# A change to a kernel

A Trainium2 kernel in raw Bass. Each change is traced through the code before it is run; then its result is given, and at the end why.

## The inputs

The reference program's inputs, by name, type and shape:

~~~text
L0_attn_hidden_states: float32 [16, 512, 256]
L0_attn_qkv_w: float32 [768, 256]
L0_attn_q_norm_w: float32 [256]
L0_attn_k_norm_w: float32 [256]
L0_attn_lr_proj_w: float32 [12, 256]
L0_attn_lr_proj_b: float32 [12]
L0_attn_w0: float32 [4, 128, 64]
L0_attn_w1: float32 [4, 64, 128]
L0_attn_w2: float32 [4, 128, 64]
L0_ffn_centroids: float32 [16, 256]
L0_ffn_expert_biases: float32 [16]
L0_ffn_Wr: float32 [16, 256, 256]
L0_ffn_br: float32 [16, 256]
L0_ffn_Ws: float32 [2, 256, 256]
L0_ffn_bs: float32 [2, 256]
L1_attn_gamma: float32 [256]
L1_attn_w_qkv: float32 [256, 3072]
L1_attn_w_out: float32 [1024, 256]
L1_ffn_weight: float32 [256, 256]
L1_ffn_alpha: float32 [1]
L1_ffn_bias: float32 [256]
~~~

## The kernel

This version passes the check below. Parts that the changes do not touch are left out, as marked.

~~~python
from contextlib import ExitStack
import concourse.bass as bass
from concourse import mybir
F32 = mybir.dt.float32
F32R = mybir.dt.float32r
ALU = mybir.AluOpType
ACT = mybir.ActivationFunctionType
AX = mybir.AxisListType
P = 128
D = 256
KD = D // P
NE = 16
NS = 2
FH, FD, FM = 4, 64, 128
H, DH = 16, 64
S = 512
TB = S // P
HP = H // 2
U = 2
GU = TB // U
TOP = 2
class Step:
    def __init__(self, reg, scale, const):
        self.reg, self.scale, self.const = reg, scale, const
# ... lines 25 to 31 left out
    def times(self, per, k=0):
        base = per * self.const + k
        return base if self.reg is None else self.reg * (self.scale * per) + base
def after(eng, sem, per, step, k):
    value = step.times(per, k)
# ... lines 37 to 47 left out
class Kept:
    def __init__(self, nc, ctx, tiles):
        def sb(name, shape, dt=F32):
            return ctx.enter_context(nc.sbuf_tensor(name, shape, dt))
# ... lines 52 to 54 left out
        self.alpha_bc = sb("alpha_bc", [P, 1])
class Sorted:
    def __init__(self, nc, ctx, tiles):
        def sb(name, shape, dt=F32):
            return ctx.enter_context(nc.sbuf_tensor(name, shape, dt))
# ... lines 60 to 64 left out
def need(eng, sem, per, n, k):
    if per * n + k > 0 and n >= 0:
        eng.wait_ge(sem, per * n + k)
def route(nc, io, rows, part, region, jobs, kept, order, raw, raw_in):
    x_dram = io["x"].rearrange("(g t p) d -> g p t d", t=TB, p=P)
    GN = x_dram.shape[0]
    NU = GN * GU
    XR, XN, XT = 3, 5, 7
    spare = rows.shape[0] - NE * region
    with ExitStack() as ctx:
        def sb(name, shape, dt=F32):
            return ctx.enter_context(nc.sbuf_tensor(f"{name}_a", shape, dt))
        def sem(name):
            return ctx.enter_context(nc.semaphore(f"{name}_a"))
        def bank(name, n=1):
            return ctx.enter_context(nc.psum_tensor(f"{name}_a", [P, n, 512], F32))
# ... lines 81 to 99 left out
        before = sb("before", [P, P], F32R)
# ... lines 101 to 103 left out
        power = sb("power", [P, 2, 12])
        eps = sb("eps", [P, 8])
# ... lines 106 to 113 left out
        stats = sb("stats", [P, 2, TB, 6])
        mv = sb("mv", [P, 2, TB, 2])
        rstd = sb("rstd", [P, 2, 3, TB])
# ... lines 117 to 127 left out
        acc = sb("acc", [P, 2, U, D])
# ... lines 129 to 145 left out
        psB = bank("psB")
        psC = bank("psC")
        small_in = [sem(f"small_in{i}") for i in range(8)]
        x_in = [sem(f"x_in{i}") for i in range(XR)]
        stored = [sem(f"stored{i}") for i in range(2)]
        sent = [sem(f"sent{i}") for i in range(XN)]
        (const_in, const_pool, const_dve, split_act, split_dve, tern_dve, tern_pe, ln_dve, ln_pool, ln_act, t_pe,
         t_act, t_dve, r_pe, r_act, r_dve, z_pool, zs_dve, zq_dve, q_pe, q_act, q_dve, g_pe, g_act, g_dve, g_pool, b_pe, b_act,
         rt_dve, rt_act, c_pe, tb_dve, tb_in, ends_in) = map(sem, (
# ... lines 155 to 168 left out
        def _(sp):
            def load_x(g):
                if g < GN:
# ... lines 172 to 186 left out
            sp.dma_start(kept.alpha_bc[:], io["alpha"].partition_broadcast(P)).then_inc(const_in, 16)
            sp.wait_ge(const_pool, POOL_CONST)
# ... lines 189 to 195 stand in the diff
                if v % 2 == 0 and v >= -4:
                    load_x((v + 4) // 2 + XR)
# ... lines 198 to 201 left out
                if v == NU:
# ... lines 203 to 206 left out
            for r in range(XN):
                sp.wait_ge(sent[r], 16 * TOP * TB * len(range(r, GN, XN)))
            for e in range(NE):
                at = sp.value_load(ends_u[0:1, e:e + 1], min_val=0, max_val=NE * region - P)
                sp.dma_start(rows[bass.ds(at, P), :], zeros[:]).then_inc(ends_in, 16)
            sp.wait_ge(ends_in, 16 * (NE + spare // P))
            sp.wait_ge(tb_in, 32)
            for r in range(2):
                sp.wait_ge(stored[r], 16 * (NU // 2))
        @block.gpsimd
        def _(g):
            own = [0]
            def const(ins):
                ins.then_inc(const_pool, 1)
# ... lines 221 to 247 left out
            def hidden_low(u, p):
                c = 2 * u + p
                need(g, g_act, 2, c, 2)
                g.tensor_tensor(hd[1][:, u % 2, p], th[:, c % 2], hd[0][:, u % 2, p].bitcast(F32),
                                ALU.subtract).then_inc(g_pool, 1)
            def scatter(v, which):
                q, first = (v - 1) // 2, TB * ((v - 1) % 2)
                if 0 <= q < GN:
                    need(g, rt_dve, ROUTE, q, ROUTE)
                    for i in which:
                        t, k = (first + i) // TOP, (first + i) % TOP
                        n = q * TB + t
                        g.indirect_dma_start(out=rows[:, :], out_offset=bass.IndirectOffsetOnAxis(
                            ap=kept.place[:, k, n:n + 1], axis=0), in_=xn[:, q % XN, t], in_offset=None).then_inc(sent[q % XN], 16)
            for v in steps:
                f2 = v + 2
                if 0 <= f2 < NU:
                    need(g, zs_dve, 1, f2, 1)
                    need(g, zq_dve, 3, f2 - 4, 1)
                    g.tensor_tensor(sums[:, f2 % 4, :, FH:FH + 1], sums[:, f2 % 4, :, FH:FH + 1], eps[:, 4:4 + U].unsqueeze(2),
                                    ALU.add).then_inc(z_pool, 1)
# ... lines 269 to 285 stand in the diff
        @block.scalar
        def _(a):
            a.wait_ge(small_in[IN_Q], 16)
            a.activation(wq[0][:], raw_q[:], ACT.Copy).then_inc(split_act, 1)
            def rest_of_weights():
                for w, source, i in ((w0, raw_0, IN_0), (w2, raw_2, IN_2)):
                    a.wait_ge(small_in[i], 16)
                    a.activation(w[0][:], source[:], ACT.Copy).then_inc(split_act, 1)
                a.wait_ge(small_in[IN_1], 16)
                a.activation(w1[0][:], raw_1[:], ACT.Copy, scale=0.5).then_inc(split_act, 1)
                a.wait_ge(tern_dve, 4)
                a.activation(wshare[0][:], mean_s[:], ACT.Copy).then_inc(split_act, 1)
                a.wait_ge(tern_dve, 6)
                a.wait_ge(const_pool, POOL_CONST)
                a.activation(bshare[0:1, :], mean_b[:], ACT.Copy).then_inc(split_act, 1)
            def hidden_tanh(u, p):
# ... lines 302 to 305 left out
                a.activation(th[:, c % 2], psG[:, :, 0:U * P], ACT.Tanh, scale=0.5).then_inc(g_act, 1)
            def hidden_high(u, p):
                c = 2 * u + p
                need(a, g_dve, 2, c, 2)
                need(a, b_pe, 1, u - 2, 1)
                a.activation(hd[0][:, u % 2, p], th[:, c % 2], ACT.Copy).then_inc(g_act, 1)
            for v in steps:
                f1, f3, f4 = v + 1, v + 3, v + 4
                if 0 <= v < NU:
                    hidden_tanh(v, 0)
                if 0 <= f4 < NU:
                    need(a, t_pe, 1, f4, 1)
                    need(a, b_pe, 1, f4 - XT, 1)
# ... lines 319 to 324 stand in the diff
                    need(a, r_act, 3, f3 - 2, 2)
                    for t in range(U):
                        a.activation(junk[:, f3 % 2, t], psR[:, t, 0:D], ACT.Square, scale=float(D) ** -0.5,
                                     accum_out=sums[:, f3 % 4, t, FH:FH + 1]).then_inc(r_act, 1)
                if 0 <= v < NU:
                    hidden_tanh(v, 1)
                if 0 <= f3 < NU:
# ... lines 332 to 334 left out
                if 0 <= f1 < NU:
                    need(a, q_pe, 1, f1, 1)
                    need(a, g_pe, 2, f1 - 2, 2)
# ... lines 338 to 351 stand in the diff
                        need(a, t_pe, 1, GU * (g - XN) + GU - 1, 1)
                    for t in range(TB):
                        a.activation(xn[:, g % XN, t], x[:, g % XR, t], ACT.Identity, bias=rstd[:, g % 2, 2, t:t + 1],
                                     scale=rstd[:, g % 2, 1, t:t + 1]).then_inc(ln_act, 1)
                q = (v + 2) // 2
                if v % 2 == 0 and 0 <= q < GN:
# ... lines 358 to 362 left out
        def _(v_):
            v = v_
            own = [0]
            def chain(ins):
                ins.then_inc(tern_dve, 1)
                own[0] += 1
                v.wait_ge(tern_dve, own[0])
            def rest_of_weights():
# ... lines 371 to 382 left out
                v.scalar_tensor_tensor(out=w1[1][:], in0=raw_1[:], scalar=0.5, in1=w1[0][:].bitcast(F32),
                                       op0=ALU.mult, op1=ALU.subtract).then_inc(split_dve, 1)
# ... lines 385 to 398 left out
            def hidden_product(u, p):
                c = 2 * u + p
                need(v, g_act, 2, c, 1)
                v.scalar_tensor_tensor(out=th[:, c % 2], in0=th[:, c % 2], scalar=1.0, in1=psG[:, :, 0:U * P],
                                       op0=ALU.add, op1=ALU.mult).then_inc(g_dve, 1)
                need(v, g_dve, 2, c, 1)
                v.tensor_tensor(th[:, c % 2], th[:, c % 2], psG[:, :, U * P:2 * U * P], ALU.mult).then_inc(g_dve, 1)
            def route_op(q, k, ins):
                ins.then_inc(rt_dve, 1)
# ... lines 408 to 447 left out
            def tables(ins):
                ins.then_inc(tb_dve, 1)
                last[0] += 1
                v.wait_ge(tb_dve, last[0])
            def make_tables():
# ... lines 453 to 463 left out
                v.tensor_reduce(jobs_f[:, 0], upto[:, 0], AX.X, ALU.add).then_inc(tb_dve, 1)
                v.tensor_tensor(upto[:, 1], upto[:, 0], in_tiles(tiles_f[:, 0], 2), ALU.mult).then_inc(tb_dve, 1)
# ... lines 466 to 471 left out
                v.scalar_tensor_tensor(out=jobs_u[:, 1], in0=jobs_f[:, 1], scalar=-float(P), in1=jobs_f[:, 2],
                                       op0=ALU.mult, op1=ALU.add).then_inc(tb_dve, 1)
            for s in steps:
# ... lines 475 to 481 left out
                if 0 <= f1 < NU:
                    need(v, z_pool, 2, f1, 2)
                    root = roots[:, f1 % 4]
                    v.scalar_tensor_tensor(out=qs[:, f1 % 4, 0], in0=root[:, :, FH:FH + 1].to_broadcast([P, U, FH]),
                                           scalar=1e-5, in1=root[:, :, 0:FH], op0=ALU.mult, op1=ALU.add).then_inc(zq_dve, 1)
                    need(v, zq_dve, 3, f1, 1)
                    v.reciprocal(qs[:, f1 % 4, 1], qs[:, f1 % 4, 0]).then_inc(zq_dve, 1)
                    need(v, zq_dve, 3, f1, 2)
                    need(v, q_pe, 1, f1 - 2, 1)
                    v.tensor_tensor(qn[:, f1 % 2].rearrange("p t (h d) -> p (t h) d", h=FH),
                                    qw[:, f1 % 3].rearrange("p t (h d) -> p (t h) d", h=FH),
                                    qs[:, f1 % 4, 1].rearrange("p t h -> p (t h)").unsqueeze(2).to_broadcast([P, U * FH, FD]),
                                    ALU.mult).then_inc(zq_dve, 1)
                if 0 <= f3 < NU:
# ... lines 496 to 498 left out
                    at = f3 % GU * U
                    v.tensor_tensor(qw[:, f3 % 3], psR[:, :, 0:D], in_tiles(qw_bc[:], U), ALU.mult).then_inc(r_dve, 1)
                    v.tensor_tensor(score[:, f3 // GU % 2, at:at + U], psR[:, :, D:D + NE], in_tiles(ebias_bc[:], U),
                                    ALU.add).then_inc(r_dve, 1)
                if s % 2 == 1 and 0 <= (s + 1) // 2 < GN:
                    choose((s + 1) // 2)
                if s % 2 == 0 and 0 <= s // 2 < GN:
# ... lines 506 to 511 stand in the diff
                                    ALU.add).then_inc(zs_dve, 1)
                if 0 <= f1 < NU:
                    need(v, q_act, 1, f1, 1)
                    v.tensor_tensor(qt[1][:, f1 % 2].rearrange("p a b c -> p (a b c)"), psQ[:, 0],
                                    qt[0][:, f1 % 2].rearrange("p a b c -> p (a b c)").bitcast(F32), ALU.subtract).then_inc(q_dve, 1)
                if s % 2 == 0 and 0 <= (s + 6) // 2 < GN:
                    g = (s + 6) // 2
                    v.wait_ge(x_in[g % XR], 16 * (g // XR + 1))
                    for t in range(TB):
                        v.bn_stats(stats[:, g % 2, t], x[:, g % XR, t]).then_inc(ln_dve, 1)
                    need(v, ln_dve, 9, g, 4)
                    need(v, ln_pool, 2, g - 2, 1)
                    for t in range(TB):
                        v.bn_aggr(mv[:, g % 2, t], stats[:, g % 2, t]).then_inc(ln_dve, 1)
                q = (s + 2) // 2
                if s % 2 == 0 and 0 <= q < GN:
# ... lines 528 to 538 stand in the diff
                                   (order.pick[:], masks[:, 0]), (rank_up[:], counts_i[:, 0:NE]),
                                   (ebase[:], counts_i[:, NE:2 * NE]), (jcol[:], counts_i[:, 2 * NE:2 * NE + 4])):
# ... lines 541 to 550 left out
                if s == NU - 1:
                    make_tables()
        @block.tensor
        def _(pe):
# ... lines 555 to 574 left out
            for v in steps:
# ... lines 576 to 578 left out
                if 0 <= f4 < NU:
                    g = f4 // GU
                    at = f4 % GU * U
# ... lines 582 to 601 left out
                if 0 <= f1 < NU:
                    need(pe, zq_dve, 3, f1, 3)
                    need(pe, q_dve, 1, f1 - 1, 1)
                    for p in range(FH // 2):
                        for t in range(U):
                            at = (p * U + t) * P
# ... lines 608 to 647 left out
def experts(nc, io, rows, results, region, jobs, early, kept, order, raw, raw_in):
    with ExitStack() as ctx:
        def sb(name, shape, dt=F32):
            return ctx.enter_context(nc.sbuf_tensor(f"{name}_e", shape, dt))
        def sem(name):
            return ctx.enter_context(nc.semaphore(f"{name}_e"))
        def bank(name, n=1):
            return ctx.enter_context(nc.psum_tensor(f"{name}_e", [P, n, 512], F32))
# ... lines 656 to 665 left out
        psY = bank("psY", 3)
# ... lines 667 to 755 left out
        def _(pe):
            def turn(n):
                if n < PAIRS:
# ... lines 759 to 762 left out
                    for t in range(U):
                        j = n * U + t
                        for k in range(KD):
                            at = (t * KD + k) * P
# ... lines 767 to 770 left out
            for n in range(PAIRS):
# ... lines 772 to 778 left out
                for t in range(U):
                    j = n * U + t
                    at = pe.value_load(order.table[0:1, j:j + 1], min_val=0, max_val=(NE - 1) * D)
# ... lines 782 to 790 left out
def phase_b(nc, io, xT_hi, xT_lo, base_dram, results, part_dram, early, kept):
    B = base_dram.shape[0]
    NH = B * H
# ... lines 794 to 797 left out
    with ExitStack() as ctx:
        def sb(name, shape, dt=F32):
            return ctx.enter_context(nc.sbuf_tensor(f"{name}_b", shape, dt))
        def sem(name):
            return ctx.enter_context(nc.semaphore(f"{name}_b"))
        inverse_dram = nc.dram_tensor("inverse_dram", [2, 2, S], F32, kind="Internal").ap()
        def bank(name, n=1):
            return ctx.enter_context(nc.psum_tensor(f"{name}_b", [P, n, 512], F32))
# ... lines 806 to 813 left out
        vals = [sb("vals_hi", [P, TB, H, DH + 1], F32R), sb("vals_lo", [P, TB, H, DH], F32R)]
# ... lines 815 to 820 left out
        acc = sb("acc", [P, TB, D])
# ... lines 822 to 825 left out
        fsum = sb("fsum", [P, 3, D])
        fx = sb("fx", [P, D])
        fy = sb("fy", [P, 2, TOP, D])
        fr = sb("fr", [P, D])
        ft = [sb(f"ft_{p}", [P, KD, P], F32R) for p in ("hi", "lo")]
# ... lines 831 to 837 stand in the diff
        psX = bank("psX")
        psY = bank("psY")
        w_in = [early.k_in] + [sem(f"w_in{i}") for i in range(1, 8)]
        (w_act, w_dve, ready, const_dve, kq_pe, kq_act, kq_dve, dup_k, dup_q, sn_pe, mx_dve, mt_pe, mr_dve,
         st_pe, exp_act, ph_act, ph_dve, pl_pool, pv_pe, nm_act, nm_dve, nm_pool, inv_out, inv_in, ot_act, ot_pool, v_pe, v_act, v_dve, o_pe, o_dve) = map(sem, (
             "w_act", "w_dve", "ready", "const_dve", "kq_pe", "kq_act", "kq_dve", "dup_k", "dup_q", "sn_pe",
             "mx_dve", "mt_pe", "mr_dve", "st_pe", "exp_act", "ph_act", "ph_dve", "pl_pool", "pv_pe", "nm_act", "nm_dve", "nm_pool", "inv_out", "inv_in", "ot_act",
             "ot_pool", "v_pe", "v_act", "v_dve", "o_pe", "o_dve"))
        spread_in = [sem(f"spread_in{j}") for j in range(2)]
        base_in = [sem(f"base_in{j}") for j in range(TB // U)]
        out_st = [sem(f"out_st{j}") for j in range(TB // U)]
# ... lines 849 to 857 stand in the diff
        wqkv_v = io["w_qkv"].rearrange("(k p) n -> p k n", p=P)
        for which, half in ((1, 0), (0, 0), (2, 0), (2, 1), (1, 1), (0, 1)):
            first = which * H * DH + half * S
# ... lines 861 to 867 left out
        STAGES = [flat(outs[:]), flat(pf[:, 0]), flat(pf[:, 1]), flat(inverse[:]), flat(acc[:])]
        def staged(c):
            return STAGES[c % len(STAGES)].rearrange("p (a b) -> p a b", a=chunks[c][0].shape[1])
        def value_slots(part, t, half):
# ... lines 872 to 893 stand in the diff
        def pair_at(g, d):
            return Step(g.reg, HP, (g.const + d) // 2)
        def unit(g):
            kind, d, number = UNITS[g.const % H]
            b = batch(g, d)
            if kind == "F" and number == 0 and b.const == B:
                return kind, b, number
            return (kind, b, number) if b.within(0, B) else None
        def former(g):
            for d in range(1, H):
                if unit(g + -d) is not None:
                    return unit(g + -d)
# ... lines 906 to 909 left out
        def q_unit(g):
            p = pair_at(g, 2)
            return p if g.const % 2 == 0 and p.within(0, NP) else None
        block = ctx.enter_context(nc.Block())
        def for_steps(eng, step):
            for g in range(-22, NH + 11):
                step(Step(None, H, g))
        @block.sync
        def _(sp):
            def load_weights(c):
                sp.dma_start(staged(c), chunks[c][0]).then_inc(w_in[c], 16)
# ... lines 921 to 923 left out
            def load_base(b, j):
                after(sp, out_st[j], 16, b + -1, 16)
                sp.wait_ge(base_out[b.const % 2], 16 * TB * (b.const // 2 + 1))
                sp.dma_start(acc[:, U * j:U * j + U], base_dram[b.const, :, U * j:U * j + U, :]).then_inc(base_in[j], 16)
            def fetch(g):
                if g.const % H in LOADS:
                    n = ahead(g, LOADS[g.const % H])
                    if n is not None:
# ... lines 932 to 938 stand in the diff
                u = unit(g + -1)
                if u is None or u[0] != "F":
                    return
                n = TB * u[1].const + u[2]
                if n < NT:
                    at = slice(n % TB * P, (n % TB + 1) * P)
                    need(sp, f_act, 1, n, 1)
                    sp.dma_start(xT_hi[n // TB, :, :, at], ft[0][:].bitcast(F32)).then_inc(ft_out, 16)
                    need(sp, f_dve, 1, n, 1)
                    sp.dma_start(xT_lo[n // TB, :, :, at], ft[1][:].bitcast(F32)).then_inc(ft_out, 16)
                if n > 0:
                    m = n - 1
                    need(sp, fb_dve, 1, m, 1)
                    sp.dma_start(base_dram[m // TB, :, m % TB, :], fsum[:, m % 3]).then_inc(base_out[m // TB % 2], 16)
            def spread_sums(g):
                m = g + -1
                if m.within(0, NH):
# ... lines 956 to 962 left out
            def step(g):
# ... lines 964 to 975 left out
                if g.const % H == 12 and batch(g, 1).within(0, B):
                    after(sp, kq_pe, 2, pair_at(g, 2), 2)
                    sp.wait_ge(ft_out, 32 * TB * (batch(g, 1).const + 1))
# ... lines 979 to 1002 left out
                if b is not None:
                    after(sp, o_dve, OS, b, OS // 2 + j + 1)
                    sp.dma_start(out_dram[b.const, j], acc[:, U * j:U * j + U]).then_inc(out_st[j], 16)
                b, j = last_unit(g + -1)
                if b is not None and (b + 1).within(0, B):
                    load_base(b + 1, j)
                fetch(g)
            sp.dma_start(fbias_bc[:], io["fbias"].partition_broadcast(P)).then_inc(bias_in, 16)
# ... lines 1011 to 1014 left out
        def _(pool):
            identity = otf[:, 0:P]
# ... lines 1017 to 1025 stand in the diff
            def step(g):
                def low(c):
                    if c == 0:
# ... lines 1029 to 1031 left out
                    pool.tensor_tensor(pp[1][:, c], pf[:, c], pp[0][:, c].bitcast(F32), ALU.subtract).then_inc(pl_pool, 1)
                if g.const % H in GATHERS:
# ... lines 1034 to 1051 stand in the diff
                    pool.tensor_tensor(ot[1][:, p.slot(HP)], otf[:], ot[0][:, p.slot(HP)].bitcast(F32),
                                       ALU.subtract).then_inc(ot_pool, 1)
                if g.within(0, NH):
                    low(0)
                p = pair_at(g, -4)
                if g.const % 2 == 0 and p.within(0, NP):
                    after(pool, inv_in, 32, p, 32)
                    after(pool, nm_act, 4, p, 4)
                    after(pool, ot_pool, 1, p + -1, 1)
# ... lines 1061 to 1066 stand in the diff
            def split_high(c):
                src, (hi, lo), scaled = chunks[c]
# ... lines 1069 to 1071 left out
                if scaled:
                    for k in range(KD):
                        a.activation(hi[:, k], staged(c)[:, k], ACT.Copy, scale=gamma1[:, k:k + 1]).then_inc(w_act, 1)
                else:
                    a.activation(hi, staged(c), ACT.Copy).then_inc(w_act, KD)
            def step(g):
# ... lines 1078 to 1081 left out
                def high():
                    after(a, exp_act, 2, g, 1)
                    after(a, pv_pe, 2, g + -1, 1)
                    a.activation(pp[0][:, 0], pf[:, 0], ACT.Copy).then_inc(ph_act, 1)
                def values_high():
                    if unit(g) is not None and unit(g)[0] == "V":
                        kind, b, number = unit(g)
                        half, t = number // TB, number % TB
                        after(a, v_pe, 8, b, number + 1)
                        after(a, pv_pe, 2, Step(b.reg, H, (b.const - 1) * H + half * 8 + 7), 2)
                        if number == 0 and b.reg is None and b.const == 0:
                            a.wait_ge(ready, READY)
                        a.activation(value_slots(0, t, half), value_heads(psY[:, 0]), ACT.Copy).then_inc(v_act, 1)
                here, p = g.within(0, NH), q_unit(g)
                if g.reg is None and g.const == 0:
                    a.wait_ge(w_dve, KD * len(chunks))
                n = tile_at(g, 0)
# ... lines 1099 to 1106 stand in the diff
                        if n > 0:
                            a.wait_ge(ft_out, 32 * n)
                        a.activation(ft[0][:].rearrange("p a b -> p (a b)"), psY[:, 0, 0:D], ACT.Copy).then_inc(f_act, 1)
                def part(dst, j, scale):
                    a.activation(dst[0:DH, 2 * p.slot(2) + j], psX[j * DH:(j + 1) * DH, 0], ACT.Copy,
                                 scale=scale).then_inc(kq_act, 1)
                if p is not None:
# ... lines 1114 to 1116 left out
                    part(kA, 1, 1.0)
                if here:
# ... lines 1119 to 1124 stand in the diff
                    mine, other = slice(j * DH, (j + 1) * DH), slice((1 - j) * DH, (1 - j) * DH + 1)
                    values, total = slice(0, DH), slice(DH, DH + 1)
                    after(a, pv_pe, 2, m, 2)
                    after(a, nm_pool, 1, q + -2, 1)
                    a.activation(inverse[other, r], psV[total, m.slot(2)], ACT.Copy).then_inc(nm_act, 1)
                    a.activation(outs[mine, r], psV[values, m.slot(2)], ACT.Copy).then_inc(nm_act, 1)
                if p is not None:
# ... lines 1132 to 1135 left out
                if g.const % 2 == 0 and done.within(0, NP):
                    after(a, nm_pool, 1, done, 1)
                    if done.slot(HP) < HP // 2:
                        after(a, o_pe, OS, batch(g + -4, -1), OS // 2)
                    else:
# ... lines 1141 to 1147 stand in the diff
            for_steps(a, step)
        @block.vector
        def _(v):
            v.memset(kB[DH:DH + TB].bitcast(F32), 1.0).then_inc(const_dve, 1)
            v.wait_ge(gamma_in, 16 * KD)
            v.tensor_scalar(gamma1[:], gamma1[:], 1.0, None, ALU.add).then_inc(const_dve, 1)
            v.wait_ge(const_dve, 2)
            def split_low(c):
                src, (hi, lo), scaled = chunks[c]
                if scaled:
                    for k in range(KD):
                        v.wait_ge(w_act, KD * c + k + 1)
                        v.scalar_tensor_tensor(out=lo[:, k], in0=staged(c)[:, k], scalar=gamma1[:, k:k + 1],
                                               in1=hi[:, k].bitcast(F32), op0=ALU.mult,
# ... lines 1162 to 1165 left out
            def step(g):
                p = q_unit(g)
                def low(dst, hi, j, k, scale):
                    slot = 2 * p.slot(2) + j
                    after(v, kq_act, 4, p, k)
                    v.scalar_tensor_tensor(out=dst(slot), in0=psX[j * DH:(j + 1) * DH, 0], scalar=scale,
                                           in1=hi[0:DH, slot].bitcast(F32), op0=ALU.mult,
                                           op1=ALU.subtract).then_inc(kq_dve, 1)
                if p is not None:
# ... lines 1175 to 1181 left out
                if n.within(0, NH):
                    maximum(0)
                if n.within(0, NH):
                    maximum(1)
                if g.within(0, NH):
# ... lines 1187 to 1207 stand in the diff
                        after(v, mt_pe, 1, n, 1)
                        v.tensor_tensor(qB[DH:DH + TB, n.slot(4)].rearrange("r (t p) -> r t p", t=TB),
                                        psN[0:TB, 0, 0:P].unsqueeze(1).to_broadcast([TB, TB, P]),
                                        own_tile[:].unsqueeze(2).to_broadcast([TB, TB, P]), ALU.mult).then_inc(mr_dve, 1)
                def q_low(j):
                    if p is not None:
# ... lines 1214 to 1218 left out
                if unit(g) is not None:
                    kind, b, number = unit(g)
                    if kind == "V":
                        half, t = number // TB, number % TB
                        after(v, v_act, 8, b, number + 1)
                        v.tensor_tensor(value_slots(1, t, half), value_heads(psY[:, 0]),
                                        value_slots(0, t, half).bitcast(F32), ALU.subtract).then_inc(v_dve, 1)
                    elif kind == "O":
# ... lines 1227 to 1232 left out
                        here = acc[:, U * j:U * j + U]
                        v.tensor_tensor(here, psY[:, 0].rearrange("p (t n) -> p t n", t=U), here, ALU.add).then_inc(o_dve, 1)
                    else:
                        k = TB * b.const + number
                        if k < NT:
                            need(v, f_act, 1, k, 1)
                        else:
                            need(v, f_pe, 1, k, 1)
# ... lines 1241 to 1247 stand in the diff
                            if k > 0:
# ... lines 1249 to 1283 stand in the diff
            v.wait_ge(ready, READY)
            v.tensor_copy(ident[:], otf[:, 0:P]).then_inc(const_dve, 1)
            for_steps(v, step)
        @block.tensor
        def _(pe):
# ... lines 1289 to 1293 left out
            pe.wait_ge(ready, READY)
# ... lines 1295 to 1299 left out
            def kq(g, p, which):
                if p is None:
# ... lines 1302 to 1439 left out
def two_layers(nc, **io):
    N = io["x"].shape[0]
    B = N // S
# ... lines 1443 to 1450 left out
    base = nc.dram_tensor("base_dram", [B, P, TB, D], F32, kind="Internal").ap()
    with ExitStack() as ctx:
        early = Early(nc, ctx)
        kept = Kept(nc, ctx, N // P)
# ... lines 1455 to 1483 left out
def kernel(**inputs):
# ... lines 1485 to 1490 left out
    for name, value in lay_out(inputs).items():
        value = np.ascontiguousarray(value)
# ... lines 1493 to 1498 left out
~~~

## The check

Each version is built for the chip and then run in the instruction-level simulator with its race detector on. The run must end, and the outputs must be finite and agree with the reference within bounds. A version can fail by a data race, a semaphore race, a deadlock, NaN or inf, wrong values, a read of memory that it has not written, or a refusal by the build. The simulator fills memory that was never written with NaN and refuses most reads of bytes that still belong to an earlier tile.

## Change 1, to the kernel above

~~~diff
--- before.py
+++ after.py
@@ -189,7 +189,7 @@
             for i in range(spare // P):
                 sp.dma_start(rows[NE * region + i * P:NE * region + (i + 1) * P, :], zeros[:]).then_inc(ends_in, 16)
             for v in steps:
-                u = v - 1
+                u = v - 2
                 if 0 <= u < NU:
                     need(sp, b_act, 1, u, 1)
                     sp.dma_start(part[u], acc[:, u % 2]).then_inc(stored[u % 2], 16)
@@ -269,17 +269,17 @@
                     need(g, z_pool, 2, f2, 1)
                     g.tensor_tensor(roots[:, f2 % 4].rearrange("p a b -> p (a b)"), sums[:, f2 % 4].rearrange("p a b -> p (a b)"),
                                     power[:, 1, 0:U * (FH + 1)], ALU.pow).then_inc(z_pool, 1)
-                scatter(v, (0, 1))
-                if 0 <= v < NU:
-                    hidden_low(v, 0)
-                scatter(v, (2,))
-                if v % 2 == 0 and 0 <= (v + 6) // 2 < GN:
-                    a = (v + 6) // 2
+                if v % 2 == 1 and 0 <= (v + 5) // 2 < GN:
+                    a = (v + 5) // 2
                     need(g, ln_dve, 9, a, 8)
                     need(g, ln_act, TB, a - 2, TB)
                     g.tensor_tensor(rstd[:, a % 2, 0], mv[:, a % 2, :, 1], eps[:, 0:TB], ALU.add).then_inc(ln_pool, 1)
                     need(g, ln_pool, 2, a, 1)
                     g.tensor_tensor(rstd[:, a % 2, 1], rstd[:, a % 2, 0], power[:, 0, 0:TB], ALU.pow).then_inc(ln_pool, 1)
+                scatter(v, (0, 1))
+                if 0 <= v < NU:
+                    hidden_low(v, 0)
+                scatter(v, (2,))
                 scatter(v, (3,))
                 if 0 <= v < NU:
                     hidden_low(v, 1)
@@ -319,6 +319,12 @@
                     a.activation(xt[0][:, f4 % XT].rearrange("p a b c -> p (a b c)"), psT[:, 0], ACT.Copy).then_inc(t_act, 1)
                 if 0 <= v < NU:
                     hidden_high(v, 0)
+                u = v - 2
+                if 0 <= u < NU:
+                    need(a, b_pe, 1, u, 1)
+                    if u >= 2:
+                        a.wait_ge(stored[u % 2], 16 * (u // 2))
+                    a.activation(acc[:, u % 2].rearrange("p a b -> p (a b)"), psB[:, 0], ACT.Copy).then_inc(b_act, 1)
                 if 0 <= f3 < NU:
                     need(a, r_pe, 1, f3, 1)
                     need(a, z_pool, 2, f3 - 4, 2)
@@ -338,14 +344,8 @@
                     a.activation(qt[0][:, f1 % 2].rearrange("p a b c -> p (a b c)"), psQ[:, 0], ACT.Copy).then_inc(q_act, 1)
                 if 0 <= v < NU:
                     hidden_high(v, 1)
-                u = v - 1
-                if 0 <= u < NU:
-                    need(a, b_pe, 1, u, 1)
-                    if u >= 2:
-                        a.wait_ge(stored[u % 2], 16 * (u // 2))
-                    a.activation(acc[:, u % 2].rearrange("p a b -> p (a b)"), psB[:, 0], ACT.Copy).then_inc(b_act, 1)
-                if v % 2 == 0 and 0 <= (v + 6) // 2 < GN:
-                    g = (v + 6) // 2
+                if v % 2 == 1 and 0 <= (v + 5) // 2 < GN:
+                    g = (v + 5) // 2
                     need(a, ln_dve, 9, g, 9)
                     if g >= XN:
                         a.wait_ge(sent[g % XN], 16 * TOP * TB * (g // XN))
@@ -506,6 +506,11 @@
                     settle_places(s // 2)
                 if 0 <= s < NU:
                     hidden_product(s, 1)
+                if s % 2 == 1 and 0 <= (s + 5) // 2 < GN:
+                    g = (s + 5) // 2
+                    need(v, ln_pool, 2, g, 2)
+                    v.scalar_tensor_tensor(out=rstd[:, g % 2, 2], in0=mv[:, g % 2, :, 0], scalar=-1.0, in1=rstd[:, g % 2, 1],
+                                           op0=ALU.mult, op1=ALU.mult).then_inc(ln_dve, 1)
                 if 0 <= f3 < NU:
                     need(v, r_act, 3, f3, 3)
                     v.tensor_reduce(sums[:, f3 % 4, :, 0:FH], z2[:, f3 % 2].rearrange("p t (h d) -> p t h d", h=FH), AX.X,
@@ -528,11 +533,6 @@
                     highest(q)
                 if s % 2 == 1 and 0 <= (s + 1) // 2 < GN:
                     choose_second((s + 1) // 2)
-                if s % 2 == 0 and 0 <= (s + 6) // 2 < GN:
-                    g = (s + 6) // 2
-                    need(v, ln_pool, 2, g, 2)
-                    v.scalar_tensor_tensor(out=rstd[:, g % 2, 2], in0=mv[:, g % 2, :, 0], scalar=-1.0, in1=rstd[:, g % 2, 1],
-                                           op0=ALU.mult, op1=ALU.mult).then_inc(ln_dve, 1)
                 if s == -6:
                     v.wait_ge(const_pool, POOL_CONST)
                     for to, of in ((before[:], masks[:, 1]), (behind[:], masks[:, 2]), (every[:], masks[:, 3]),
@@ -831,7 +831,7 @@
         fbias_bc = sb("fbias_bc", [P, D])
         columns = sb("columns", [P, 32])
         power, eps, stats = columns[:, 0:2], columns[:, 2:3], columns[:, 4:10]
-        mv, root, fac = [columns[:, at:at + 2 * n].rearrange("p (r n) -> p r n", r=2) for at, n in ((10, 2), (14, 3), (20, 6))]
+        mv, root, fac = [columns[:, at:at + 2 * n].rearrange("p (r n) -> p r n", r=2) for at, n in ((10, 3), (16, 2), (20, 4))]
         psN = bank("psN", 2)
         psS = bank("psS", 2)
         psV = bank("psV", 2)
@@ -849,9 +849,9 @@
         base_out = [sem(f"base_out{r}") for r in range(2)]
         gathered = [sem(f"gathered{r}") for r in range(2)]
         sums_in = [sem(f"sums_in{r}") for r in range(3)]
-        s_dve, s_pool, fr_act, f_pe, f_act, f_dve, fb_dve, fb2_dve, ft_out, fx_in, bias_in = map(sem, (
-            "s_dve", "s_pool", "fr_act", "f_pe", "f_act", "f_dve", "fb_dve", "fb2_dve", "ft_out", "fx_in", "bias_in"))
-        READY = 8
+        s_dve, s_pool, fr_act, f_pe, f_act, f_dve, fb_dve, fb2_dve, fx_pool, ft_out, fx_in, bias_in = map(sem, (
+            "s_dve", "s_pool", "fr_act", "f_pe", "f_act", "f_dve", "fb_dve", "fb2_dve", "fx_pool", "ft_out", "fx_in", "bias_in"))
+        READY = 7
         def flat(ap):
             return ap.rearrange("p a b -> p (a b)")
         chunks = []
@@ -872,22 +872,22 @@
             return vals[part][:, t, half * HP:(half + 1) * HP, 0:DH]
         def value_heads(ap):
             return ap.rearrange("p (h d) -> p h d", h=HP)
-        UNITS = {0: ("V", 0, 3), 1: ("F", 1, 0), 2: ("V", 0, 4), 3: ("V", 0, 5), 4: ("F", 1, 1), 5: ("V", 0, 6),
-                 6: ("V", 0, 7), 7: ("F", 1, 2), 8: ("O", -1, 2), 9: ("F", 1, 3), 10: ("O", -1, 3),
-                 11: ("O", 0, 0), 12: ("O", 0, 1), 13: ("V", 1, 0), 14: ("V", 1, 1), 15: ("V", 1, 2)}
+        UNITS = {0: ("V", 0, 3), 1: ("F", 1, 0), 2: ("O", -1, 1), 3: ("F", 1, 1), 4: ("V", 0, 4), 5: ("V", 0, 5),
+                 6: ("V", 0, 6), 7: ("V", 0, 7), 8: ("O", -1, 2), 9: ("F", 1, 2), 10: ("O", -1, 3),
+                 11: ("F", 1, 3), 12: ("O", 0, 0), 13: ("V", 1, 0), 14: ("V", 1, 1), 15: ("V", 1, 2)}
         OS = 2 * (TB // U)
-        FIRST = {1: 0, 4: 1, 7: 2, 9: 3}
-        SD = 11
+        FIRST = {1: 0, 3: 1, 9: 2, 11: 3}
+        SD = 8
         def tile_at(g, d):
             k = g.const + d
             if k % H not in FIRST:
                 return None
             n = TB * (k // H + 1) + FIRST[k % H]
             return n if 0 <= n < NT else None
-        GATHERS = {10: (0, 0), 11: (0, 1), 12: (1, 0), 13: (1, 1), 0: (2, 0), 1: (2, 1), 3: (3, 0), 4: (3, 1)}
-        LOADS = {12: 0, 15: 1, 2: 2, 5: 3}
+        GATHERS = {9: (0, 0), 10: (0, 1), 11: (1, 0), 12: (1, 1), 1: (2, 0), 2: (2, 1), 3: (3, 0), 4: (3, 1)}
+        LOADS = {12: 0, 14: 1, 3: 2, 6: 3}
         def ahead(g, i):
-            n = TB * (g.const // H + (2 if g.const % H >= 10 else 1)) + i
+            n = TB * (g.const // H + (2 if g.const % H >= 9 else 1)) + i
             return n if 0 <= n < NT else None
         def batch(g, d=0):
             return Step(g.reg, 1, g.const // H + d)
@@ -932,7 +932,7 @@
                         if n >= 3:
                             m = n - 3
                             sp.wait_ge(base_out[m // TB % 2], 16 * (TB * (m // TB // 2) + m % TB + 1))
-                        need(sp, s_dve, SD, n - 1, 1)
+                        need(sp, fx_pool, 1, n - 1, 1)
                         sp.dma_start(fsum[:, n % 3], part_dram[n // U, :, n % U]).then_inc(sums_in[n % 3], 16)
                         sp.dma_start(fx[:], x_dram[n]).then_inc(fx_in, 16)
             def put(g):
@@ -1017,9 +1017,9 @@
             pool.memset(identity, 0.0).then_inc(ready, 1)
             pool.memset(own_tile[:], 0.0).then_inc(ready, 1)
             pool.memset(vals[0][:, :, :, DH:DH + 1].bitcast(F32), 1.0).then_inc(ready, 1)
-            for tile, value in ((power[:, 0:1], -0.5), (power[:, 1:2], 0.5), (eps, 1e-5)):
+            for tile, value in ((power, 0.5), (eps, 1e-5)):
                 pool.memset(tile, value).then_inc(ready, 1)
-            pool.wait_ge(ready, 6)
+            pool.wait_ge(ready, 5)
             for tile, width in ((identity, P), (own_tile[:], TB)):
                 pool.affine_select(out=tile, in_=tile, compare_op=ALU.not_equal, fill=1.0, base=0,
                                    pattern=[[-1, width]], channel_multiplier=1).then_inc(ready, 1)
@@ -1034,18 +1034,15 @@
                     i, k = GATHERS[g.const % H]
                     n = ahead(g, i)
                     if n is not None:
-                        need(pool, s_dve, SD, n - 2, 3)
+                        need(pool, s_dve, SD, n - 2, 2)
                         pool.indirect_dma_start(out=fy[:, n % 2, k], out_offset=None, in_=results[:, :],
                                                 in_offset=bass.IndirectOffsetOnAxis(ap=kept.place[:, k, n:n + 1], axis=0)
                                                 ).then_inc(gathered[n % 2], 16)
-                n = tile_at(g, 2)
+                n = tile_at(g, 4)
                 if n is not None:
-                    need(pool, s_dve, SD, n, 5)
-                    need(pool, s_dve, SD, n - 2, SD)
-                    pool.tensor_tensor(root[:, n % 2, 2:3], mv[:, n % 2, 1:2], eps, ALU.add).then_inc(s_pool, 1)
-                    need(pool, s_pool, 3, n, 1)
-                    pool.tensor_tensor(root[:, n % 2, 0:1], root[:, n % 2, 2:3], power[:, 0:1], ALU.pow).then_inc(s_pool, 1)
-                    pool.tensor_tensor(root[:, n % 2, 1:2], mv[:, n % 2, 1:2], power[:, 1:2], ALU.pow).then_inc(s_pool, 1)
+                    pool.wait_ge(sums_in[n % 3], 16 * (n // 3 + 1))
+                    pool.wait_ge(fx_in, 16 * (n + 1))
+                    pool.tensor_tensor(fsum[:, n % 3], fsum[:, n % 3], fx[:], ALU.add).then_inc(fx_pool, 1)
                 p = pair_at(g, -5)
                 if g.const % 2 == 1 and p.within(0, NP):
                     after(pool, ot_act, 1, p, 1)
@@ -1061,6 +1058,13 @@
                     pool.tensor_tensor(otf[:], outs[:, p.slot(2)], inverse[:, p.slot(2)], ALU.mult).then_inc(nm_pool, 1)
                 if g.within(0, NH):
                     low(1)
+                n = tile_at(g, 3)
+                if n is not None:
+                    need(pool, s_dve, SD, n, 4)
+                    need(pool, s_dve, SD, n - 2, SD)
+                    pool.tensor_tensor(mv[:, n % 2, 2:3], mv[:, n % 2, 1:2], eps, ALU.add).then_inc(s_pool, 1)
+                    need(pool, s_pool, 2, n, 1)
+                    pool.tensor_tensor(root[:, n % 2], mv[:, n % 2, 1:3], power, ALU.pow).then_inc(s_pool, 1)
             for_steps(pool, step)
         @block.scalar
         def _(a):
@@ -1099,8 +1103,8 @@
                 if n is not None:
                     need(a, s_dve, SD, n, SD)
                     need(a, f_pe, 1, n - 1, 1)
-                    a.activation(fr[:], fsum[:, n % 3], ACT.Identity, bias=fac[:, n % 2, 4:5],
-                                 scale=fac[:, n % 2, 3:4]).then_inc(fr_act, 1)
+                    a.activation(fr[:], fsum[:, n % 3], ACT.Identity, bias=fac[:, n % 2, 2:3],
+                                 scale=fac[:, n % 2, 0:1]).then_inc(fr_act, 1)
                 def rows_high():
                     if n is not None:
                         need(a, f_pe, 1, n, 1)
@@ -1119,6 +1123,7 @@
                     exp(0)
                     high()
                     exp(1)
+                rows_high()
                 m = g + -1
                 if m.within(0, NH):
                     q, r, j = pair_at(m, 0), pair_at(m, 0).slot(2), m.const % 2
@@ -1141,7 +1146,6 @@
                         after(a, o_pe, OS, batch(g + -4), 0)
                     a.activation(ot[0][:, done.slot(HP)], otf[:], ACT.Copy).then_inc(ot_act, 1)
                 values_high()
-                rows_high()
                 if g.reg is None:
                     for c in SPLITS.get(g.const, ()):
                         split_high(c)
@@ -1187,21 +1191,21 @@
                     after(v, exp_act, 2, g, 2)
                     after(v, pv_pe, 2, g + -1, 2)
                     v.tensor_copy(pp[0][:, 1], pf[:, 1]).then_inc(ph_dve, 1)
-                m = tile_at(g, 1)
+                m = tile_at(g, 2)
                 if m is not None:
-                    f = fac[:, m % 2]
-                    need(v, s_pool, 3, m, 3)
+                    f, scale = fac[:, m % 2], float(D) ** -0.5
+                    need(v, s_pool, 2, m, 2)
                     need(v, fr_act, 1, m - 2, 1)
-                    v.tensor_tensor(f[:, 0:1], root[:, m % 2, 0:1], root[:, m % 2, 1:2], ALU.mult).then_inc(s_dve, 1)
+                    need(v, fb2_dve, 1, m - 2, 1)
+                    both = root[:, m % 2]
+                    v.scalar_tensor_tensor(out=both[:, 0:1], in0=both[:, 1:2], scalar=1e-12 * scale, in1=both[:, 0:1],
+                                           op0=ALU.mult, op1=ALU.max).then_inc(s_dve, 1)
+                    need(v, s_dve, SD, m, 5)
+                    v.reciprocal(f[:, 0:2], both).then_inc(s_dve, 1)
                     need(v, s_dve, SD, m, 6)
-                    v.tensor_scalar(f[:, 1:2], f[:, 0:1], 1e-12 * float(D) ** -0.5, None, ALU.max).then_inc(s_dve, 1)
-                    need(v, s_dve, SD, m, 7)
-                    v.reciprocal(f[:, 2:3], f[:, 1:2]).then_inc(s_dve, 1)
-                    v.tensor_scalar(f[:, 5:6], f[:, 1:2], kept.alpha_bc[:, 0:1], None, ALU.mult).then_inc(s_dve, 1)
-                    need(v, s_dve, SD, m, 8)
-                    v.tensor_tensor(f[:, 3:4], f[:, 2:3], root[:, m % 2, 0:1], ALU.mult).then_inc(s_dve, 1)
-                    need(v, s_dve, SD, m, 10)
-                    v.scalar_tensor_tensor(out=f[:, 4:5], in0=mv[:, m % 2, 0:1], scalar=-1.0, in1=f[:, 3:4],
+                    v.scalar_tensor_tensor(out=f[:, 3:4], in0=both[:, 0:1], scalar=kept.alpha_bc[:, 0:1], in1=f[:, 1:2],
+                                           op0=ALU.mult, op1=ALU.mult).then_inc(s_dve, 1)
+                    v.scalar_tensor_tensor(out=f[:, 2:3], in0=mv[:, m % 2, 0:1], scalar=-1.0, in1=f[:, 0:1],
                                            op0=ALU.mult, op1=ALU.mult).then_inc(s_dve, 1)
                 def row():
                     if n.within(0, NH):
@@ -1241,7 +1245,7 @@
                         if k > 0:
                             kk = k - 1
                             base = fsum[:, kk % 3]
-                            ins = v.scalar_tensor_tensor(out=base, in0=psY[:, 0, D:2 * D], scalar=fac[:, kk % 2, 5:6],
+                            ins = v.scalar_tensor_tensor(out=base, in0=psY[:, 0, D:2 * D], scalar=fac[:, kk % 2, 3:4],
                                                          in1=base, op0=ALU.mult, op1=ALU.add)
                             ins.then_inc(fb2_dve, 1)
                         if k < NT:
@@ -1249,35 +1253,35 @@
                                 v.wait_ge(ft_out, 32 * k)
                             v.tensor_tensor(ft[1][:].rearrange("p a b -> p (a b)"), psY[:, 0, 0:D],
                                             ft[0][:].rearrange("p a b -> p (a b)").bitcast(F32), ALU.subtract).then_inc(f_dve, 1)
-                        if k > 0:
-                            if kk == 0:
-                                v.wait_ge(bias_in, 16)
-                            need(v, fb2_dve, 1, kk, 1)
-                            v.tensor_tensor(base, base, fbias_bc[:], ALU.add).then_inc(fb_dve, 1)
                 if g.const % 2 == 1:
                     row()
+                if unit(g) is not None and unit(g)[0] == "F":
+                    k = TB * unit(g)[1].const + unit(g)[2]
+                    if k > 0:
+                        if k == 1:
+                            v.wait_ge(bias_in, 16)
+                        need(v, fb2_dve, 1, k - 1, 1)
+                        v.tensor_tensor(fsum[:, (k - 1) % 3], fsum[:, (k - 1) % 3], fbias_bc[:], ALU.add).then_inc(fb_dve, 1)
                 done = pair_at(g, -3)
                 if g.const % 2 == 1 and done.within(0, NP):
                     for j in range(2):
                         after(v, spread_in[j], 16, done, 16)
                     r = done.slot(2)
                     v.reciprocal(spread[:, r], spread[:, r]).then_inc(nm_dve, 1)
-                m = tile_at(g, 3)
+                m = tile_at(g, 4)
                 if m is not None:
                     total = fsum[:, m % 3]
-                    v.wait_ge(sums_in[m % 3], 16 * (m // 3 + 1))
-                    v.wait_ge(fx_in, 16 * (m + 1))
-                    v.tensor_tensor(total, total, fx[:], ALU.add).then_inc(s_dve, 1)
+                    need(v, fx_pool, 1, m, 1)
                     v.wait_ge(gathered[m % 2], 16 * TOP * (m // 2 + 1))
                     for k in range(TOP):
-                        need(v, s_dve, SD, m, k + 1)
+                        need(v, s_dve, SD, m, k)
                         v.scalar_tensor_tensor(out=total, in0=fy[:, m % 2, k], scalar=kept.share[k][:, m:m + 1],
                                                in1=total, op0=ALU.mult, op1=ALU.add).then_inc(s_dve, 1)
+                    need(v, s_dve, SD, m, 2)
+                    v.bn_stats(stats, total).then_inc(s_dve, 1)
                     need(v, s_dve, SD, m, 3)
-                    v.bn_stats(stats, total).then_inc(s_dve, 1)
-                    need(v, s_dve, SD, m, 4)
-                    need(v, s_pool, 3, m - 2, 3)
-                    v.bn_aggr(mv[:, m % 2], stats).then_inc(s_dve, 1)
+                    need(v, s_pool, 2, m - 2, 2)
+                    v.bn_aggr(mv[:, m % 2, 0:2], stats).then_inc(s_dve, 1)
                 if g.reg is None:
                     for c in SPLITS.get(g.const, ()):
                         split_low(c)
~~~

### Trace

1. Hunks in order.
- SP route loop: the store of `part[u]` uses `u = v - 2` (`acc`, `b_act`, `stored`).
- Pool route loop: the LN block moves to odd `v`, `a = (v + 5) // 2`, ahead of `scatter` (`rstd`, `mv`, `ln_pool`).
- ACT: the `psB` copy moves after `hidden_high(v, 0)` with `u = v - 2`; the `xn` block moves to odd `v`.
- DVE: `rstd[.., 2]` moves to odd `s`.
- phase_b columns: `mv` is 3 wide, `root` 2, `fac` 4.
- Semaphores: `fx_pool` is added; `READY` goes from 8 to 7.
- `UNITS`, `FIRST`, `SD` (11 to 8), `GATHERS`, `LOADS` and `ahead` are altered.
- SP load: `need(sp, fx_pool, 1, n - 1, 1)` replaces the `s_dve` wait.
- Pool: power memsets, gather wait count 2, a new `fsum + fx` add, and the pow pair moved to `tile_at(g, 3)`.
- ACT: `fac` columns renumbered, `rows_high()` moved earlier.
- DVE: factor block at `tile_at(g, 2)`, bias add moved after `row()`, sum block at `tile_at(g, 4)`.

2. Route LN. `bn_stats`/`bn_aggr` of g run at s = 2g-6 and give counts 9g+1 to 9g+8. The last op now runs at s = 2g-5 and gives 9g+9; the next group starts at s = 2g-4, so the count stays in order. Pool at v = 2g-5 waits `ln_dve` 9g+8, which DVE reached one step earlier. DVE at s = 2g-5 waits `ln_pool` 2g+2; Pool reaches that after its roots, whose `zs_dve` for f2 = v+2 came from DVE at s = v-1. Does Pool wait for something later in DVE's same step? Its preceding `hidden_low(v-1, 1)` needs only step v-1 of ACT and DVE, so no cycle follows. ACT's `xn` block at v = 2g-5 waits 9g+9 and still precedes f4 = 2g at v = 2g-4.

3. Route store. ACT writes `acc[u % 2]` after `stored[u % 2]` reaches 16*(u//2), and SP stores u after `b_act` u+1, so slot reuse is ordered. The last u = NU-1 now needs v = NU+1 in `steps`. The definition of `steps` and PE's order for psB are left out, so nothing is concluded from them. If `steps` ended at NU, the final `stored` wait would not be met; that stays open.

4. Column layout. `columns` is [P, 32]: power 0:2, eps 2:3, stats 4:10, `mv` 10:16, `root` 16:20, `fac` 20:28. There is no overlap. `power` is 0.5 in both columns, and `mv[:, r, 1:3]` is (var, var+eps), so `root` is (sqrt(var), sqrt(var+eps)). `READY`: three memsets, two more, then two selects, 5 + 2 = 7. The wait for 5 and `READY = 7` agree.

5. Factors. `both[0] = max(sqrt(var), 1e-12*scale*sqrt(var+eps))`, `f[0:2]` are its reciprocals, `f[3] = both0*alpha*f1`, `f[2] = -mean*f0`. ACT reads scale 0:1 and bias 2:3, and the base update reads 3:4. This is the old product multiplied through by sqrt(var+eps), so the algebra closes.

6. `s_dve` counting. Per tile: two sums, `bn_stats`, `bn_aggr` (4), then max, reciprocal and two products (4), total 8 = `SD`. F positions for tiles 0 to 3 are -15, -13, -7, -5 (from `n = TB * (k // H + 1) + FIRST`). The sum block runs at F-4: -19, -17, -11, -9. The factor block runs at F-2: -17, -15, -9, -7. At g = -17 the factor block of tile 0 comes first in the step and the sum block of tile 1 later, so counts 1 to 8 belong to tile 0. The order holds.

7. Loads. `LOADS` residue 12 with g//H = -2 gives g = -20, n = TB*(-2+2)+0 = 0. Residue 14 gives g = -18 for n = 1, then residue 3 gives -13 for n = 2 and residue 6 gives -10 for n = 3. Each is one or two steps before Pool's add at -19, -17, -11, -9. All are inside `range(-22, NH + 11)`. The `fx` reuse is guarded by `fx_pool`, which Pool increments when its read of `fx` is done.

8. Gathers. Is every `GATHERS` entry of tile 0 within the same range? The new table has `9: (0, 0), 10: (0, 1)`, and `ahead` adds 2 for residues `>= 9`. n = 0 requires TB*(g//H + 2) + 0 = 0, hence g//H = -2. Residue 9 gives g = -32 + 9 = -23; residue 10 gives g = -22. The loop is `for g in range(-22, NH + 11)`, and no hunk touches it. So the step g = -23 is never issued. The old table had residue 10 for (0, 0), which is -22, the first trip.

9. Could another line issue that gather? The next g with residue 9 is -7, where g//H = -1 and n = 4. The Pool prologue of phase_b appears whole in its hunk: memsets, the wait and the selects, with no gather. The lines left out after it are inside `low(c)`. So for tile 0 only k = 1 is gathered, at g = -22, and `gathered[0]` receives 16.

10. The consequence is followed on DVE. At g = -19, m = 0: `need(v, fx_pool, 1, m, 1)` can be met, then `v.wait_ge(gathered[m % 2], 16 * TOP * (m // 2 + 1))` asks for 32. `gathered[0]` stands at 16. The next increments to it are tile 2's, at residues 1 and 2, g = -15 and -14.

11. On Pool, tile 1's gathers at -21 and -20 go to `gathered[1]` and do not help. At g = -15 Pool runs `need(pool, s_dve, SD, n - 2, 2)` with n = 2: 8*0 + 2 = 2, so it waits `s_dve >= 2`. The first `s_dve` increment stands after DVE's wait for 32. Earlier, at g = -18 (`tile_at(g, 3)`, tile 0), Pool already runs `need(pool, s_dve, SD, n, 4)`, a wait for 4, so it stops there even sooner. Neither wait can be met.

12. The remaining places. `UNITS` still covers V 0 to 7, F 0 to 3 and O 0 to 3, with O 1 shifted to residue 2 of the next batch; the matching left-out O lines are not judged. The moved bias add waits `fb2_dve` k, and the `fbias_bc` wait at k == 1 remains. The Pool add writes `fsum` after `sums_in` and `fx_in`, and DVE waits `fx_pool`.

13. Weighing. The missing gather is certain on every schedule: DVE waits for 32 on a semaphore that holds 16, and Pool, the only source of the rest, waits for DVE's `s_dve`. The open point about `steps` would also end in a wait that nobody meets. No read of the ungathered `fy` slot occurs, because the wait stands before it. The forecast is a deadlock in phase_b.

Verdict before the run: it deadlocks (chance of passing: 4 in 100).

### Result

The version deadlocked.

~~~text
DeadlockException: Deadlock detected!
simulate(): machine quiescent with 21 timeline(s) still parked — deadlock:
  core 0 I-15612: parked on SemWait { wait: SyncWait { sync_type: semaphore, id: 234, ant_name: Some("f_act_b"), wait_mode: sem_ge_imm, wait_value: Some(1), wait_reg: None }, receive_overhead_ns: 0 }
  core 0 I-18163: parked on SemWait { wait: SyncWait { sync_type: semaphore, id: 230, ant_name: Some("s_dve_b"), wait_mode: sem_ge_imm, wait_value: Some(4), wait_reg: None }, receive_overhead_ns: 35 }
  core 0 I-20966: parked on SemWait { wait: SyncWait { sync_type: semaphore, id: 230, ant_name: Some("s_dve_b"), wait_mode: sem_ge_imm, wait_value: Some(8), wait_reg: None }, receive_overhead_ns: 8 }
  core 0 I-26350: parked on SemWait { wait: SyncWait { sync_type: semaphore, id: 225, ant_name: Some("gathered0_b"), wait_mode: sem_ge_imm, wait_value: Some(32), wait_reg: None }, receive_overhead_ns: 7 }
[cut]
~~~

## Trying a fix

Steps 8 to 11 found the reported fault: the printed waits `gathered0_b` 32 and `s_dve_b` 4 are DVE's and Pool's, and the list is cut. A repair must issue step g = -23. The same deadlock would return later: at g = -7 DVE's factor block for m = 3 waits `fb2_dve` 2, incremented by tile 2's F unit further down that step.

~~~diff
--- before.py
+++ after.py
@@ -913,5 +913,5 @@
         block = ctx.enter_context(nc.Block())
         def for_steps(eng, step):
-            for g in range(-22, NH + 11):
+            for g in range(-23, NH + 11):
                 step(Step(None, H, g))
         @block.sync
@@ -1192,20 +1192,4 @@
                     after(v, pv_pe, 2, g + -1, 2)
                     v.tensor_copy(pp[0][:, 1], pf[:, 1]).then_inc(ph_dve, 1)
-                m = tile_at(g, 2)
-                if m is not None:
-                    f, scale = fac[:, m % 2], float(D) ** -0.5
-                    need(v, s_pool, 2, m, 2)
-                    need(v, fr_act, 1, m - 2, 1)
-                    need(v, fb2_dve, 1, m - 2, 1)
-                    both = root[:, m % 2]
-                    v.scalar_tensor_tensor(out=both[:, 0:1], in0=both[:, 1:2], scalar=1e-12 * scale, in1=both[:, 0:1],
-                                           op0=ALU.mult, op1=ALU.max).then_inc(s_dve, 1)
-                    need(v, s_dve, SD, m, 5)
-                    v.reciprocal(f[:, 0:2], both).then_inc(s_dve, 1)
-                    need(v, s_dve, SD, m, 6)
-                    v.scalar_tensor_tensor(out=f[:, 3:4], in0=both[:, 0:1], scalar=kept.alpha_bc[:, 0:1], in1=f[:, 1:2],
-                                           op0=ALU.mult, op1=ALU.mult).then_inc(s_dve, 1)
-                    v.scalar_tensor_tensor(out=f[:, 2:3], in0=mv[:, m % 2, 0:1], scalar=-1.0, in1=f[:, 0:1],
-                                           op0=ALU.mult, op1=ALU.mult).then_inc(s_dve, 1)
                 def row():
                     if n.within(0, NH):
@@ -1256,4 +1240,20 @@
                 if g.const % 2 == 1:
                     row()
+                m = tile_at(g, 2)
+                if m is not None:
+                    f, scale = fac[:, m % 2], float(D) ** -0.5
+                    need(v, s_pool, 2, m, 2)
+                    need(v, fr_act, 1, m - 2, 1)
+                    need(v, fb2_dve, 1, m - 2, 1)
+                    both = root[:, m % 2]
+                    v.scalar_tensor_tensor(out=both[:, 0:1], in0=both[:, 1:2], scalar=1e-12 * scale, in1=both[:, 0:1],
+                                           op0=ALU.mult, op1=ALU.max).then_inc(s_dve, 1)
+                    need(v, s_dve, SD, m, 5)
+                    v.reciprocal(f[:, 0:2], both).then_inc(s_dve, 1)
+                    need(v, s_dve, SD, m, 6)
+                    v.scalar_tensor_tensor(out=f[:, 3:4], in0=both[:, 0:1], scalar=kept.alpha_bc[:, 0:1], in1=f[:, 1:2],
+                                           op0=ALU.mult, op1=ALU.mult).then_inc(s_dve, 1)
+                    v.scalar_tensor_tensor(out=f[:, 2:3], in0=mv[:, m % 2, 0:1], scalar=-1.0, in1=f[:, 0:1],
+                                           op0=ALU.mult, op1=ALU.mult).then_inc(s_dve, 1)
                 if unit(g) is not None and unit(g)[0] == "F":
                     k = TB * unit(g)[1].const + unit(g)[2]
~~~

Step -23 issues the missing gather, and the printed range guards make its other work empty. The moved block follows the read of `fac` by the F unit, still precedes the sum block, and so keeps the `s_dve` order. One risk rests on left-out lines: SP waits `ft_out` at residue 12, the step in which tile 3 is now put, and `put` may be called after that wait. A pass is somewhat more likely than not. Chance of passing: 66 in 100.

The patched version passed the check.

The run confirms that the patched version ends with agreeing outputs in the simulator; it was not run on a chip. It does not test either hunk alone. The patch cures both deadlocks and keeps every wait. The factor block now also stands behind `row()` in its step. The deadlock at g = -7 is not the same one returning but a separate fault, which the messages do not report; it is read from the code. Nor must a repair issue step g = -23: tile 0's missing gather could also be issued at a step inside the old range or before the loop. The doubt over `put` was a guess at left-out lines, and the run removes it.

## Why change 1 failed

A table entry is issued only if its step lies inside the loop. Before the change, `GATHERS` had `10: (0, 0)`, which put tile 0's first gather at g = -22, the first trip of `range(-22, NH + 11)`.

The second fault has its own rule: an engine runs its stream in order, so it cannot wait for an increment of its own that stands later in that stream. `fac[:, m % 2]` is free for tile m once tile m - 1's F unit has read tile m - 2's factor. The old factor block ran at `tile_at(g, 1)`, and F units stood at least two steps apart, so that read lay in an earlier step. The change moved the block to `tile_at(g, 2)`; where the F units stand exactly two apart, both share a step, and the block came first. Placed behind the F unit, the wait is met.

A chip would hang too: the Trainium skill's page on debugging hangs names unsatisfiable semaphore waits as a cause.

The trace in hindsight. The forecast was right, by the right cause. Step 8 decided it, and steps 9 to 11 hold with it.

The trace missed the second deadlock. Steps 5 and 6 went through the factor block without testing `need(v, fb2_dve, 1, m - 2, 1)`, although step 6 had the numbers: tile 3's factor block and tile 2's F unit are both at g = -7. The patched version orders the two.

Step 3 left open whether `steps` reaches NU + 1. The patched version keeps `u = v - 2` and passes, which settles that doubt.

To carry over. When a change moves entries of a step table earlier, compute the first step of tile 0 for each entry and compare it with the loop's lower bound. When it adds or moves a wait on an engine's own counter, or moves the increment, check that the increment stands earlier in that engine's order.
